# Row selection by indirect-DMA gather instead of one-hot matmuls, with the prologue of the cross-attention kernel reordered around it

A Trainium2 kernel in raw Bass, reviewed for correctness before it was run.

## The reference

~~~python
import numpy as np
import jax
import jax.numpy as jnp
def _softmax(x, axis=-1):
    return jax.nn.softmax(x, axis=axis)
def _gelu(x):
    return jax.nn.gelu(x, approximate=True)
def _silu(x):
    return jax.nn.silu(x)
def _sigmoid(x):
    return jax.nn.sigmoid(x)
def _layernorm(x, axis=-1, eps=1e-05):
    m = jnp.mean(x, axis=axis, keepdims=True)
    v = jnp.var(x, axis=axis, keepdims=True)
    return (x - m) / jnp.sqrt(v + eps)
def _scatter_add(tgt, idx, src, axis=0):
    return tgt.at[idx].add(src)
def _segment_sum(src, seg, n):
    return jax.ops.segment_sum(src, seg, n)
kernel_name = 'mk_xattn_seq_d1_seqx_r2_07db13'
def setup_inputs(seed: int=0):
    np.random.seed(seed)
    _w = jnp.asarray
    def _rec_inputs():
        import jax
        import jax.numpy as jnp
        _rk = jax.random.key(seed)
        x = -7.109e-05 + 0.9999 * jax.random.normal(jax.random.fold_in(_rk, 1), (8, 224, 512), jnp.float32)
        _lenS = 224 - jax.random.randint(jax.random.fold_in(_rk, 7), (8,), 0, max(1, 224 // 4) + 1, jnp.int32)
        _lenS2 = 750 - jax.random.randint(jax.random.fold_in(_rk, 8), (8,), 0, max(1, 750 // 4) + 1, jnp.int32)
        _ctx_1024P = jax.random.normal(jax.random.fold_in(_rk, 11), (8, 16, 512), jnp.float32)
        _ctx_1024c = jax.random.dirichlet(jax.random.fold_in(_rk, 511), 0.3 * jnp.ones((16,), jnp.float32), (8, 750))
        _ctx_1024t = jnp.einsum('bsk,bkd->bsd', _ctx_1024c, _ctx_1024P)
        _ctx_1024t = _ctx_1024t * jax.lax.rsqrt(jnp.mean(jnp.square(_ctx_1024t)) + 1e-12) * 0.953939
        ctx_1024 = -5.72187e-05 + 0.999849 * (_ctx_1024t + 0.3 * jax.random.normal(jax.random.fold_in(_rk, 611), (8, 750, 512), jnp.float32))
        return (x, ctx_1024)
    x, ctx_1024 = _rec_inputs()
    def _L0_xattn_setup():
        import jax, jax.numpy as jnp
        import numpy as np
        TOPK = 10
        NUM_HEADS = 16
        key = jax.random.key(seed)
        ks = jax.random.split(key, 8)
        B, N, S, D = (32, 1024, 1024, 512)
        sc = 1.0 / np.sqrt(D)
        return {'base_hidden': jax.random.normal(ks[0], (B, N, D), jnp.float32), 'scaffold_hidden': jax.random.normal(ks[1], (B, S, D), jnp.float32), 'in_proj_w': jax.random.normal(ks[2], (3 * D, D), jnp.float32) * sc, 'in_proj_b': jax.random.normal(ks[3], (3 * D,), jnp.float32) * 0.02, 'out_w': jax.random.normal(ks[4], (D, D), jnp.float32) * sc, 'out_b': jax.random.normal(ks[5], (D,), jnp.float32) * 0.02, 'score_w': jax.random.normal(ks[6], (1, D), jnp.float32) * sc, 'score_b': jax.random.normal(ks[7], (1,), jnp.float32) * 0.02}
    _L0_xattn_all = _L0_xattn_setup()
    _L0_xattn_in = {k: v for k, v in _L0_xattn_all.items() if k in ('in_proj_w', 'in_proj_b', 'out_w', 'out_b', 'score_w', 'score_b')}
    del _L0_xattn_all
    return {'x': x, 'ctx_1024': ctx_1024, 'L0_xattn_in_proj_w': _L0_xattn_in['in_proj_w'], 'L0_xattn_in_proj_b': _L0_xattn_in['in_proj_b'], 'L0_xattn_out_w': _L0_xattn_in['out_w'], 'L0_xattn_out_b': _L0_xattn_in['out_b'], 'L0_xattn_score_w': _L0_xattn_in['score_w'], 'L0_xattn_score_b': _L0_xattn_in['score_b']}
def reference(x, ctx_1024, L0_xattn_in_proj_w, L0_xattn_in_proj_b, L0_xattn_out_w, L0_xattn_out_b, L0_xattn_score_w, L0_xattn_score_b):
    import jax
    import jax.numpy as jnp
    def _L0_xattn_ref(base_hidden, scaffold_hidden, in_proj_w, in_proj_b, out_w, out_b, score_w, score_b):
        import jax, jax.numpy as jnp
        import numpy as np
        TOPK = 10
        NUM_HEADS = 16
        B, N, D = base_hidden.shape
        H = NUM_HEADS
        dh = D // H
        scores = jnp.einsum('bnd,d->bn', base_hidden, score_w[0]) + score_b[0]
        _, topk_idx = jax.lax.top_k(scores, TOPK)
        sparse_hidden = jnp.take_along_axis(base_hidden, topk_idx[:, :, None], axis=1)
        Wq, Wk, Wv = jnp.split(in_proj_w, 3, axis=0)
        bq, bk, bv = jnp.split(in_proj_b, 3)
        q = (sparse_hidden @ Wq.T + bq).reshape(B, TOPK, H, dh).transpose(0, 2, 1, 3)
        k = (scaffold_hidden @ Wk.T + bk).reshape(B, -1, H, dh).transpose(0, 2, 1, 3)
        v = (scaffold_hidden @ Wv.T + bv).reshape(B, -1, H, dh).transpose(0, 2, 1, 3)
        scale = 1.0 / np.sqrt(dh).astype(np.float32)
        logits = jnp.einsum('bhqd,bhkd->bhqk', q, k) * scale
        attn = jax.nn.softmax(logits, axis=-1)
        o = jnp.einsum('bhqk,bhkd->bhqd', attn, v).transpose(0, 2, 1, 3).reshape(B, TOPK, D)
        attn_out = o @ out_w.T + out_b
        return base_hidden.at[jnp.arange(B)[:, None], topk_idx].set(attn_out)
    x = _L0_xattn_ref(x, ctx_1024, L0_xattn_in_proj_w, L0_xattn_in_proj_b, L0_xattn_out_w, L0_xattn_out_b, L0_xattn_score_w, L0_xattn_score_b)
    return x
_drawn_inputs = setup_inputs
def setup_inputs(seed=0):
    import zlib
    import numpy as np
    out = dict(_drawn_inputs(seed))
    spreads = {}
    factors = {'L0_xattn_in_proj_b': 8.0, 'L0_xattn_out_b': 8.0}
    for name, (base, spread) in spreads.items():
        noise = np.random.default_rng([zlib.crc32(name.encode()), seed]).standard_normal(out[name].shape)
        drawn = base * np.exp(spread * noise) if base else spread * noise
        out[name] = jnp.asarray(drawn.astype(out[name].dtype))
    for name, factor in factors.items():
        out[name] = (out[name] * factor).astype(out[name].dtype)
    return out
~~~

## The kernel before

This version passed the check below.

~~~python
from contextlib import ExitStack
import concourse.bass as bass
from concourse import mybir
F32 = mybir.dt.float32
I32 = mybir.dt.int32
U32 = mybir.dt.uint32
ALU = mybir.AluOpType
ACT = mybir.ActivationFunctionType
AX = mybir.AxisListType
RMAX = bass.bass_isa.ReduceOp.max
B, N, D, S = 8, 224, 512, 750
HEADS, TOPK = 16, 10
DH = D // HEADS
P = 128
DT = D // P
HPT = P // DH
S_T = 6
S_P = S // S_T
BANK_T = S_T // 2
X_P = N // 2
HQ = HEADS * TOPK
GROUPS = [(0, 2), (2, B)]
GB = max(b1 - b0 for b0, b1 in GROUPS)
BQ = B * TOPK
SCALE = float(DH) ** -0.5
LOWEST = -3.4028234663852886e38
QK_STEPS = DT + 1
QK_UNITS = 2 * QK_STEPS
CTX_MAIN = 120
def build(nc, x, ctx_rows, ctx_cols, wq, wk, wv, wo, in_bias, out_b, score_w, score_b, out):
    out_rows = out.rearrange("b n d -> (b n) d")
    x_pairs = x.rearrange("b (p j) d -> p b j d", j=2)
    out_pairs = out.rearrange("b (p j) d -> p b j d", j=2)
    stack = ExitStack()
    with stack:
        def sb(name, shape, dt=F32):
            return stack.enter_context(nc.sbuf_tensor(name, shape, dt))
        def ps(name, shape):
            return stack.enter_context(nc.psum_tensor(name, shape, F32))
        def sem(name):
            return stack.enter_context(nc.semaphore(name))
        x_sb = sb("x_sb", [X_P, B, 2, D])
        wq_sb = sb("wq_sb", [P, DT, D])
        wk_sb = sb("wk_sb", [P, DT, D])
        wv_sb = sb("wv_sb", [P, DT, D])
        wo_sb = sb("wo_sb", [P, DT, D])
        bias_sb = sb("bias_sb", [P, 3, DT])
        out_b_sb = sb("out_b_sb", [BQ, D])
        score_w_sb = sb("score_w_sb", [X_P, D])
        score_b_sb = sb("score_b_sb", [GB, 1])
        ctx_c = [sb(f"ctx_c{n}", [P, DT, S_T, S_P]) for n in range(2)]
        ctx_r = [sb(f"ctx_r{n}", [S_P, S_T, D]) for n in range(2)]
        ident = sb("ident", [P, P])
        ones = sb("ones", [P, P])
        own_batch = sb("own_batch", [GB, GB, TOPK])
        row_base_i = sb("row_base_i", [GB, len(GROUPS)], I32)
        row_base = sb("row_base", [GB, len(GROUPS)])
        row_id_i = sb("row_id_i", [X_P, 2, B], I32)
        row_id = sb("row_id", [X_P, 2, B])
        products = [sb(f"product{j}", [X_P, D]) for j in range(2)]
        scores = sb("scores", [X_P, 2, B])
        score_rows = sb("score_rows", [GB, N])
        score_rest = sb("score_rest", [GB, N])
        top = sb("top", [GB, 16])
        top_idx = sb("top_idx", [GB, 16], U32)
        idx_diag = sb("idx_diag", [GB, len(GROUPS), BQ])
        row_idx = sb("row_idx", [BQ, 1], U32)
        select = [sb(f"select{g}", [X_P, 2, b1 - b0, TOPK]) for g, (b0, b1) in enumerate(GROUPS)]
        picked_T = [sb(f"picked_T{g}", [P, DT, (b1 - b0) * TOPK]) for g, (b0, b1) in enumerate(GROUPS)]
        key_bias = sb("key_bias", [P, DT, P])
        q_diag = [sb(f"q_diag{g}", [P, DT, b1 - b0, HPT, TOPK])
                  for g, (b0, b1) in enumerate(GROUPS)]
        qk = sb("qk", [P, B, QK_STEPS, HQ])
        col_max = sb("col_max", [S_P, HQ])
        all_max = sb("all_max", [S_P, HQ])
        shift = sb("shift", [S_P, HQ])
        probs = [sb(f"probs{n}", [S_P, S_T, HQ]) for n in range(2)]
        prob_sum = [sb(f"prob_sum{n}", [S_P, HQ]) for n in range(2)]
        inv_sum = sb("inv_sum", [P, HQ])
        mix = sb("mix", [P, DT, HEADS, BQ])
        o_T = sb("o_T", [P, DT, BQ])
        y_sb = sb("y_sb", [BQ, D])
        logits_ps = [ps(f"logits_ps{n}", [P, 2, 512]) for n in range(2)]
        mix_ps = [ps(f"mix_ps{n}", [P, 512]) for n in range(2)]
        misc_ps = [ps(f"misc_ps{n}", [P, 512]) for n in range(2)]
        x_in = [sem(f"x_in{b}") for b in range(B)]
        score_w_in, small_in = sem("score_w_in"), sem("small_in")
        wq_in, wk_in, wv_in, wo_in = sem("wq_in"), sem("wk_in"), sem("wv_in"), sem("wo_in")
        ctx_c_in = [sem(f"ctx_c_in{n}") for n in range(2)]
        ctx_r_in = [sem(f"ctx_r_in{n}") for n in range(2)]
        consts_cleared, consts_done, vec_consts = sem("consts_cleared"), sem("consts_done"), sem("vec_consts")
        scored, scores_T, topk_step = sem("scored"), sem("scores_T"), sem("topk_step")
        idx_diag_done, idx_spread, selected = sem("idx_diag_done"), sem("idx_spread"), sem("selected")
        idx_moved, idx_ready = sem("idx_moved"), sem("idx_ready")
        picked_T_ps, picked_T_done = sem("picked_T_ps"), sem("picked_T_done")
        q_ps, q_done = sem("q_ps"), sem("q_done")
        qk_ps, qk_done = sem("qk_ps"), sem("qk_done")
        logits_done, max_done, max_step, shift_done = sem("logits_done"), sem("max_done"), sem("max_step"), sem("shift_done")
        shifted, exp_done, sum_done, den_done = sem("shifted"), sem("exp_done"), sem("sum_done"), sem("den_done")
        inv_done = sem("inv_done")
        mix_ready = [sem(f"mix_ready{n}") for n in range(2)]
        mix_out = [sem(f"mix_out{n}") for n in range(2)]
        o_ps, o_done, y_ps, y_done = sem("o_ps"), sem("o_done"), sem("y_ps"), sem("y_done")
        x_copied, scattered = sem("x_copied"), sem("scattered")
        block = stack.enter_context(nc.Block())
        @block.sync
        def _(sp):
            def load_cols(b, n):
                sp.dma_start(ctx_c[n][:, :, :, :], ctx_cols[b, :, :, :, :]).then_inc(ctx_c_in[n], 16)
            def load_rows(b, n):
                sp.dma_start(ctx_r[n][0:CTX_MAIN, :, :], ctx_rows[b, 0:CTX_MAIN, :, :]).then_inc(ctx_r_in[n], 16)
                sp.dma_start(ctx_r[n][CTX_MAIN:S_P, :, :], ctx_rows[b, CTX_MAIN:S_P, :, :]).then_inc(ctx_r_in[n], 16)
            def load_x(b0, b1):
                for b in range(b0, b1):
                    sp.dma_start(x_sb[:, b, :, :], x_pairs[:, b, :, :]).then_inc(x_in[b], 16)
            def copy_x(b):
                sp.dma_start(out_pairs[:, b, :, :], x_sb[:, b, :, :]).then_inc(x_copied, 16)
            load_x(*GROUPS[0])
            sp.dma_start(wq_sb[:, :, :], wq).then_inc(wq_in, 16)
            sp.dma_start(wk_sb[:, :, :], wk).then_inc(wk_in, 16)
            load_cols(0, 0)
            load_cols(1, 1)
            load_rows(0, 0)
            load_x(*GROUPS[1])
            load_rows(1, 1)
            for b in range(B):
                sp.wait_ge(x_in[b], 16)
            with sp.Fori(0, B // 2 - 1) as i:
                for n in range(2):
                    b = i * 2 + (2 + n)
                    sp.wait_ge(logits_done, i * 2 + (1 + n))
                    load_cols(b, n)
                    sp.wait_ge(mix_ready[1], i * 2 + (1 + n))
                    load_rows(b, n)
                    copy_x(i * 2 + n)
            copy_x(B - 2)
            copy_x(B - 1)
            sp.dma_start(wv_sb[:, :, :], wv).then_inc(wv_in, 16)
            sp.dma_start(wo_sb[:, :, :], wo).then_inc(wo_in, 16)
            sp.wait_ge(scattered, 16)
        @block.gpsimd
        def _(pool):
            pool.memset(ident[:, :], 0.0).then_inc(consts_cleared, 1)
            pool.memset(own_batch[:, :, :], 0.0).then_inc(consts_cleared, 1)
            pool.memset(idx_diag[:, :, :], 0.0).then_inc(consts_done, 1)
            pool.wait_ge(consts_cleared, 2)
            pool.affine_select(out=ident[:, :], in_=ident[:, :], compare_op=ALU.not_equal, fill=1.0,
                               base=0, pattern=[[-1, P]], channel_multiplier=1).then_inc(consts_done, 1)
            pool.affine_select(out=own_batch[:, :, :], in_=own_batch[:, :, :], compare_op=ALU.not_equal, fill=1.0,
                               base=0, pattern=[[-1, GB], [0, TOPK]], channel_multiplier=1).then_inc(consts_done, 1)
            pool.iota(row_base_i[:, :], pattern=[[GROUPS[1][0] * N, len(GROUPS)]], base=0, channel_multiplier=N)\
                .then_inc(consts_done, 1)
            pool.iota(row_id_i[:, :, :], pattern=[[1, 2], [N, B]], base=0, channel_multiplier=2).then_inc(consts_done, 1)
            for b in range(B):
                if b in (GROUPS[0][0], GROUPS[1][0]):
                    pool.wait_ge(qk_done, QK_UNITS if b < GROUPS[1][0] else 2 * QK_UNITS)
                pool.wait_ge(max_done, b + 1)
                pool.wait_ge(shifted, b)
                pool.tensor_tensor(col_max[:, :], col_max[:, :], qk[0:S_P, b, DT, :], ALU.add).then_inc(max_step, 1)
                pool.wait_ge(max_step, b * 2 + 1)
                pool.partition_all_reduce(all_max[:, :], col_max[:, :], S_P, RMAX).then_inc(max_step, 1)
                pool.wait_ge(max_step, b * 2 + 2)
                pool.tensor_tensor(shift[:, :], qk[0:S_P, b, DT, :], all_max[:, :], ALU.subtract).then_inc(shift_done, 1)
            pool.wait_ge(x_copied, 16 * B)
            pool.wait_ge(idx_ready, 1)
            pool.wait_ge(y_done, 1)
            pool.indirect_dma_start(out=out_rows, out_offset=bass.IndirectOffsetOnAxis(ap=row_idx[:, 0:1], axis=0),
                                    in_=y_sb[:, :], in_offset=None).then_inc(scattered, 16)
        @block.scalar
        def _(act):
            act.dma_start(score_w_sb[:, :], score_w.broadcast_to([X_P, D])).then_inc(score_w_in, 16)
            act.dma_start(score_b_sb[:, :], score_b.broadcast_to([GB, 1])).then_inc(small_in, 16)
            act.dma_start(bias_sb[:, :, :], in_bias).then_inc(small_in, 16)
            act.dma_start(out_b_sb[:, :], out_b.broadcast_to([BQ, D])).then_inc(small_in, 16)
            def copy_queries(g):
                b0, b1 = GROUPS[g]
                act.wait_ge(picked_T_ps, g + 1)
                nc.scalar.activation(picked_T[g][:, :, :], misc_ps[1][:, 0:DT * (b1 - b0) * TOPK]
                                     .rearrange("p (t q) -> p t q", t=DT), ACT.Copy).then_inc(picked_T_done, 1)
                for u in range(QK_UNITS):
                    step, half = u // 2, u % 2
                    act.wait_ge(qk_ps, g * QK_UNITS + u + 1)
                    nc.scalar.activation(
                        qk[:, b0:b1, step, half * (HQ // 2):(half + 1) * (HQ // 2)].rearrange("p b (e c) -> p e b c", e=2),
                        misc_ps[u % 2][:, 0:HQ // 2 * (b1 - b0)].rearrange("p (e b c) -> p e b c", e=2, b=b1 - b0),
                        ACT.Copy).then_inc(qk_done, 1)
            def exponential(b, n):
                act.wait_ge(shifted, b + 1)
                nc.scalar.activation(probs[n][:, :, :], probs[n][:, :, :], ACT.Exp, scale=SCALE).then_inc(exp_done, 1)
            copy_queries(0)
            exponential(0, 0)
            exponential(1, 1)
            copy_queries(1)
            with act.Fori(1, B // 2) as i:
                exponential(i * 2, 0)
                exponential(i * 2 + 1, 1)
        @block.vector
        def _(dve):
            def score(b):
                dve.wait_ge(x_in[b], 16)
                for j in range(2):
                    if b:
                        dve.wait_ge(scored, 2 * b + j - 1)
                    nc.vector.tensor_tensor_reduce(
                        out=products[j][:, :], in0=x_sb[:, b, j, :], in1=score_w_sb[:, :], scale=1.0, scalar=0.0,
                        op0=ALU.mult, op1=ALU.add, accum_out=scores[:, j, b:b + 1]).then_inc(scored, 1)
            def choose(g):
                b0, b1 = GROUPS[g]
                nb = b1 - b0
                steps = [0]
                def link(ins):
                    steps[0] += 1
                    ins.then_inc(topk_step, 1)
                    dve.wait_ge(topk_step, 6 * g + steps[0])
                dve.wait_ge(scores_T, g + 1)
                link(nc.vector.tensor_scalar(
                    score_rows[0:nb, :].rearrange("b (p j) -> b j p", j=2),
                    logits_ps[1][0:nb, 0, 0:N].rearrange("b (j p) -> b j p", j=2), score_b_sb[0:nb, 0:1], None, ALU.add))
                link(nc.vector.max(top[0:nb, 0:8], score_rows[0:nb, :]))
                link(nc.vector.max_index(top_idx[0:nb, 0:8], top[0:nb, 0:8], score_rows[0:nb, :]))
                link(nc.vector.match_replace(score_rest[0:nb, :], top[0:nb, 0:8], score_rows[0:nb, :], LOWEST))
                link(nc.vector.max(top[0:nb, 8:16], score_rest[0:nb, :]))
                link(nc.vector.max_index(top_idx[0:nb, 8:16], top[0:nb, 8:16], score_rest[0:nb, :]))
                nc.vector.scalar_tensor_tensor(
                    out=idx_diag[0:nb, g, b0 * TOPK:b1 * TOPK].rearrange("p (b q) -> p b q", q=TOPK),
                    in0=top_idx[0:nb, 0:TOPK].unsqueeze(1).broadcast_to([nb, nb, TOPK]),
                    scalar=row_base[0:nb, g:g + 1], in1=own_batch[0:nb, 0:nb, :], op0=ALU.add, op1=ALU.mult)\
                    .then_inc(idx_diag_done, 1)
                dve.wait_ge(idx_spread, g + 1)
                nc.vector.tensor_tensor(
                    select[g][:, :, :, :],
                    logits_ps[1][0:X_P, 1, 0:nb * TOPK].rearrange("p (b q) -> p b q", q=TOPK)
                    .unsqueeze(1).broadcast_to([X_P, 2, nb, TOPK]),
                    row_id[:, :, b0:b1].unsqueeze(3).broadcast_to([X_P, 2, nb, TOPK]), ALU.is_equal).then_inc(selected, 1)
            def move_idx():
                dve.wait_ge(idx_moved, 1)
                nc.vector.tensor_copy(row_idx[:, :], logits_ps[1][0:BQ, 0, 0:1]).then_inc(idx_ready, 1)
            def spread_queries(g):
                b0, b1 = GROUPS[g]
                nb = b1 - b0
                dve.wait_ge(q_ps, g + 1)
                for h in range(HPT):
                    rows = slice(h * DH, (h + 1) * DH)
                    last = nc.vector.tensor_tensor(
                        q_diag[g][rows, :, :, h, :],
                        misc_ps[0][rows, 0:DT * nb * TOPK].rearrange("p (t b q) -> p t b q", t=DT, b=nb),
                        bias_sb[rows, 0, :].unsqueeze(2).unsqueeze(3).broadcast_to([DH, DT, nb, TOPK]), ALU.add)
                last.then_inc(q_done, 1)
            def tiles(n):
                return logits_ps[n][0:S_P, :, 0:BANK_T * HQ].rearrange("p k (t c) -> p k t c", t=BANK_T)
            def find_max(b, n):
                dve.wait_ge(logits_done, b + 1)
                nc.vector.tensor_reduce(col_max[:, :], tiles(n).rearrange("p k t c -> p c k t"), AX.XY, ALU.max)\
                    .then_inc(max_done, 1)
            def subtract_max(b, n, waits_mix):
                dve.wait_ge(shift_done, b + 1)
                if waits_mix:
                    dve.wait_ge(mix_ready[1], b - 1)
                nc.vector.tensor_tensor(
                    probs[n][:, :, :].rearrange("p (k t) c -> p k t c", k=2), tiles(n),
                    shift[:, :].unsqueeze(1).unsqueeze(2).broadcast_to([S_P, 2, BANK_T, HQ]), ALU.add)\
                    .then_inc(shifted, 1)
            def sum_probs(b, n, waits_den):
                dve.wait_ge(exp_done, b + 1)
                if waits_den:
                    dve.wait_ge(den_done, b - 1)
                nc.vector.tensor_reduce(prob_sum[n][:, :], probs[n][:, :, :].rearrange("p t c -> p c t"), AX.X, ALU.add)\
                    .then_inc(sum_done, 1)
            def invert(b):
                dve.wait_ge(den_done, b + 1)
                if not isinstance(b, int) or b:
                    dve.wait_ge(mix_out[1], b)
                nc.vector.reciprocal(inv_sum[:, :], misc_ps[0][:, 0:HQ]).then_inc(inv_done, 1)
            def normalise(b, half):
                dve.wait_ge(inv_done, b + 1)
                dve.wait_ge(mix_ready[half], b + 1)
                nc.vector.tensor_tensor(
                    mix[:, 2 * half:2 * half + 2, :, bass.ds(b * TOPK, TOPK)],
                    mix_ps[half][:, 0:2 * HQ].rearrange("p (t h q) -> p t h q", t=2, h=HEADS),
                    inv_sum[:, :].rearrange("p (h q) -> p h q", h=HEADS).unsqueeze(1).broadcast_to([P, 2, HEADS, TOPK]),
                    ALU.mult).then_inc(mix_out[half], 1)
            def batch(b, n, waits=True):
                find_max(b, n)
                invert(b - 1)
                normalise(b - 1, 0)
                subtract_max(b, n, waits)
                normalise(b - 1, 1)
                sum_probs(b, n, waits)
            def finish_heads(k, c0, c1):
                dve.wait_ge(o_ps, k + 1)
                nc.vector.tensor_tensor(
                    o_T[:, :, c0:c1], misc_ps[1][:, 0:DT * (c1 - c0)].rearrange("p (t q) -> p t q", t=DT),
                    bias_sb[:, 2, :].unsqueeze(2).broadcast_to([P, DT, c1 - c0]), ALU.add).then_inc(o_done, 1)
            def finish_output():
                dve.wait_ge(y_ps, 1)
                nc.vector.tensor_tensor(y_sb[:, :], logits_ps[0][0:BQ, 0, :], out_b_sb[:, :], ALU.add).then_inc(y_done, 1)
            for g in range(len(GROUPS)):
                nc.vector.memset(q_diag[g][:, :, :, :, :], 0.0).then_inc(vec_consts, 1)
            nc.vector.memset(ones[:, :], 1.0).then_inc(vec_consts, 1)
            dve.wait_ge(consts_done, 5)
            nc.vector.tensor_copy(row_base[:, :], row_base_i[:, :]).then_inc(vec_consts, 1)
            nc.vector.tensor_copy(row_id[:, :, :], row_id_i[:, :, :]).then_inc(vec_consts, 1)
            dve.wait_ge(vec_consts, 5)
            dve.wait_ge(score_w_in, 16)
            score(0)
            score(1)
            dve.wait_ge(small_in, 48)
            choose(0)
            nc.vector.tensor_copy(key_bias[:, :, :], bias_sb[:, 1, :].unsqueeze(2).broadcast_to([P, DT, P]))\
                .then_inc(vec_consts, 1)
            spread_queries(0)
            find_max(0, 0)
            subtract_max(0, 0, False)
            sum_probs(0, 0, False)
            score(2)
            find_max(1, 1)
            score(3)
            subtract_max(1, 1, False)
            score(4)
            sum_probs(1, 1, False)
            score(5)
            score(6)
            invert(0)
            normalise(0, 0)
            score(7)
            normalise(0, 1)
            choose(1)
            invert(1)
            normalise(1, 0)
            normalise(1, 1)
            move_idx()
            spread_queries(1)
            find_max(2, 0)
            subtract_max(2, 0, True)
            sum_probs(2, 0, True)
            with dve.Fori(1, B // 2 - 1) as i:
                batch(i * 2 + 1, 1)
                batch(i * 2 + 2, 0)
            batch(B - 1, 1)
            finish_heads(0, 0, BQ - TOPK)
            invert(B - 1)
            normalise(B - 1, 0)
            normalise(B - 1, 1)
            finish_heads(1, BQ - TOPK, BQ)
            finish_output()
        @block.tensor
        def _(pe):
            def transpose_scores(g):
                b0, b1 = GROUPS[g]
                pe.wait_ge(scored, 2 * b1)
                if g:
                    pe.wait_ge(shifted, 2)
                for j in range(2):
                    last = nc.tensor.transpose(logits_ps[1][0:b1 - b0, 0, j * X_P:(j + 1) * X_P],
                                               scores[:, j, b0:b1], ident[0:X_P, 0:X_P])
                last.then_inc(scores_T, 1)
            def spread_idx(g):
                b0, b1 = GROUPS[g]
                pe.wait_ge(idx_diag_done, g + 1)
                nc.tensor.matmul(logits_ps[1][0:X_P, 1, 0:(b1 - b0) * TOPK], ones[0:b1 - b0, 0:X_P],
                                 idx_diag[0:b1 - b0, g, b0 * TOPK:b1 * TOPK], start=True, stop=True).then_inc(idx_spread, 1)
            def move_idx():
                for g, (b0, b1) in enumerate(GROUPS):
                    last = nc.tensor.matmul(logits_ps[1][0:BQ, 0, 0:1], idx_diag[0:b1 - b0, g, :], ones[0:b1 - b0, 0:1],
                                            start=(g == 0), stop=(g == 1))
                last.then_inc(idx_moved, 1)
            def pick(g):
                b0, b1 = GROUPS[g]
                nq = (b1 - b0) * TOPK
                pe.wait_ge(selected, g + 1)
                if g:
                    pe.wait_ge(qk_done, g * QK_UNITS)
                for b in range(b0, b1):
                    for t in range(DT):
                        c = t * nq + (b - b0) * TOPK
                        for j in range(2):
                            for h in range(HPT):
                                rows = slice(h * DH, (h + 1) * DH)
                                last = nc.tensor.matmul(
                                    misc_ps[1][rows, c:c + TOPK], x_sb[:, b, j, t * P + h * DH:t * P + (h + 1) * DH],
                                    select[g][:, j, b - b0, :], start=(j == 0), stop=(j == 1), skip_group_check=True)
                last.then_inc(picked_T_ps, 1)
            def project_queries(g):
                b0, b1 = GROUPS[g]
                nq = (b1 - b0) * TOPK
                pe.wait_ge(picked_T_done, g + 1)
                if g:
                    pe.wait_ge(inv_done, 2)
                for e in range(DT):
                    for t in range(DT):
                        for h in range(HPT):
                            last = nc.tensor.matmul(
                                misc_ps[0][h * DH:(h + 1) * DH, e * nq:(e + 1) * nq],
                                wq_sb[:, t, e * P + h * DH:e * P + (h + 1) * DH],
                                picked_T[g][:, t, :], start=(t == 0), stop=(t == DT - 1), skip_group_check=True)
                last.then_inc(q_ps, 1)
            def fold_keys(g):
                w = HPT * TOPK * (GROUPS[g][1] - GROUPS[g][0])
                pe.wait_ge(q_done, g + 1)
                for u in range(QK_UNITS):
                    step, half = u // 2, u % 2
                    if u >= 2:
                        pe.wait_ge(qk_done, g * QK_UNITS + u - 1)
                    for k in range(2):
                        e = 2 * half + k
                        keys = wk_sb[:, e, step * P:(step + 1) * P] if step < DT else key_bias[:, e, :]
                        last = nc.tensor.matmul(misc_ps[u % 2][:, k * w:(k + 1) * w], keys,
                                                q_diag[g][:, e, :, :, :].rearrange("p b h q -> p (b h q)"),
                                                start=True, stop=True)
                    last.then_inc(qk_ps, 1)
            def logits(b, n, use, waits_slot):
                pe.wait_ge(ctx_c_in[n], use * 16 + 16)
                if waits_slot:
                    pe.wait_ge(shifted, b - 1)
                for t in range(S_T):
                    for f in range(DT):
                        last = nc.tensor.matmul(
                            logits_ps[n][0:S_P, t // BANK_T, (t % BANK_T) * HQ:(t % BANK_T + 1) * HQ],
                            ctx_c[n][:, f, t, :], qk[:, b, f, :], start=(f == 0), stop=(f == DT - 1))
                last.then_inc(logits_done, 1)
            def weigh(b, n, use):
                pe.wait_ge(ctx_r_in[n], use * 32 + 32)
                pe.wait_ge(exp_done, b + 1)
                for half in range(2):
                    if not isinstance(b, int) or b:
                        pe.wait_ge(mix_out[half], b)
                    for f in range(2):
                        for t in range(S_T):
                            c = (2 * half + f) * P
                            last = nc.tensor.matmul(mix_ps[half][:, f * HQ:(f + 1) * HQ], ctx_r[n][:, t, c:c + P],
                                                    probs[n][:, t, :], start=(t == 0), stop=(t == S_T - 1))
                    last.then_inc(mix_ready[half], 1)
                    if half == 0:
                        pe.wait_ge(sum_done, b + 1)
                        if not isinstance(b, int) or b:
                            pe.wait_ge(inv_done, b)
                        nc.tensor.matmul(misc_ps[0][:, 0:HQ], ones[0:S_P, :], prob_sum[n][:, :],
                                         start=True, stop=True).then_inc(den_done, 1)
            def project_values(k, b0, b1):
                for half in range(2):
                    pe.wait_ge(mix_out[half], b1)
                w = (b1 - b0) * TOPK
                if k:
                    pe.wait_ge(o_done, k)
                for e in range(DT):
                    for t in range(DT):
                        for h in range(HPT):
                            c = e * P + h * DH
                            last = nc.tensor.matmul(misc_ps[1][h * DH:(h + 1) * DH, e * w:(e + 1) * w],
                                                    wv_sb[:, t, c:c + DH], mix[:, t, e * HPT + h, b0 * TOPK:b1 * TOPK],
                                                    start=(t == 0), stop=(t == DT - 1), skip_group_check=True)
                last.then_inc(o_ps, 1)
            def project_output():
                pe.wait_ge(o_done, 2)
                for e in range(DT):
                    last = nc.tensor.matmul(logits_ps[0][0:BQ, 0, :], o_T[:, e, :], wo_sb[:, e, :],
                                            start=(e == 0), stop=(e == DT - 1))
                last.then_inc(y_ps, 1)
            pe.wait_ge(consts_done, 5)
            pe.wait_ge(vec_consts, 3)
            transpose_scores(0)
            spread_idx(0)
            pick(0)
            pe.wait_ge(wq_in, 16)
            project_queries(0)
            pe.wait_ge(wk_in, 16)
            pe.wait_ge(vec_consts, 6)
            fold_keys(0)
            pe.wait_ge(qk_done, QK_UNITS)
            logits(0, 0, 0, False)
            logits(1, 1, 0, False)
            weigh(0, 0, 0)
            transpose_scores(1)
            weigh(1, 1, 0)
            spread_idx(1)
            pick(1)
            move_idx()
            project_queries(1)
            fold_keys(1)
            pe.wait_ge(qk_done, 2 * QK_UNITS)
            pe.wait_ge(idx_ready, 1)
            logits(2, 0, 1, True)
            with pe.Fori(1, B // 2 - 1) as i:
                logits(i * 2 + 1, 1, i, True)
                weigh(i * 2, 0, i)
                logits(i * 2 + 2, 0, i + 1, True)
                weigh(i * 2 + 1, 1, i)
            logits(B - 1, 1, B // 2 - 1, True)
            weigh(B - 2, 0, B // 2 - 1)
            pe.wait_ge(wv_in, 16)
            project_values(0, 0, B - 1)
            weigh(B - 1, 1, B // 2 - 1)
            project_values(1, B - 1, B)
            pe.wait_ge(wo_in, 16)
            project_output()
def kernel(x, ctx_1024, L0_xattn_in_proj_w, L0_xattn_in_proj_b, L0_xattn_out_w, L0_xattn_out_b,
           L0_xattn_score_w, L0_xattn_score_b):
    import numpy as np
    import concourse.bacc as bacc
    from concourse.bass_utils import run_bass_kernel_spmd
    ctx = np.asarray(ctx_1024)
    in_w = np.asarray(L0_xattn_in_proj_w)
    def in_major(w):
        return w.reshape(D, DT, P).transpose(2, 1, 0)
    arrays = {
        "x": np.asarray(x),
        "ctx_rows": ctx.reshape(B, S_P, S_T, D),
        "ctx_cols": ctx.reshape(B, S_P, S_T, DT, P).transpose(0, 4, 3, 2, 1),
        "wq": in_major(in_w[0:D]),
        "wk": in_w[D:2 * D].reshape(DT, P, D).transpose(1, 0, 2),
        "wv": in_major(in_w[2 * D:3 * D]),
        "wo": in_major(np.asarray(L0_xattn_out_w)),
        "in_bias": np.asarray(L0_xattn_in_proj_b).reshape(3, DT, P).transpose(2, 0, 1),
        "out_b": np.asarray(L0_xattn_out_b).reshape(1, D),
        "score_w": np.asarray(L0_xattn_score_w).reshape(1, D),
        "score_b": np.asarray(L0_xattn_score_b).reshape(1, 1),
    }
    nc = bacc.Bacc("TRN2", target_bir_lowering=False, num_devices=1)
    feeds, args = {}, []
    for name, a in arrays.items():
        a = np.ascontiguousarray(a)
        feeds[name + "_dram"] = a
        args.append(nc.dram_tensor(name + "_dram", a.shape, mybir.dt.from_np(a.dtype), kind="ExternalInput").ap())
    out = nc.dram_tensor("out_dram", (B, N, D), F32, kind="ExternalOutput").ap()
    build(nc, *args, out)
    return run_bass_kernel_spmd(nc, [feeds], core_ids=[0]).results[0]["out_dram"]
~~~

## The change

The kernel now fetches the top-k rows of `x` straight from DRAM with an indirect DMA per batch group and transposes them on the tensor engine. This replaces building one-hot selectors and multiplying them with `x_sb`. Score transposes and index moves go to `logits_ps[0]`, the second group's top-k work is folded in around batches 0 and 1, and bulk loads are held back until each gather has landed. Small bias loads get separate semaphores, the query projection uses full 128-wide matmuls, and dummy matmuls keep the tensor engine's clock up while it waits.

~~~diff
--- before.py
+++ after.py
@@ -25,10 +25,12 @@
 SCALE = float(DH) ** -0.5
 LOWEST = -3.4028234663852886e38
 QK_STEPS = DT + 1
 QK_UNITS = 2 * QK_STEPS
+WARM_SCORES, WARM_CHOICE, WARM_GATHER = 12, 10, 12
 CTX_MAIN = 120
 def build(nc, x, ctx_rows, ctx_cols, wq, wk, wv, wo, in_bias, out_b, score_w, score_b, out):
+    x_rows = x.rearrange("b n d -> (b n) d")
     out_rows = out.rearrange("b n d -> (b n) d")
     x_pairs = x.rearrange("b (p j) d -> p b j d", j=2)
     out_pairs = out.rearrange("b (p j) d -> p b j d", j=2)
     stack = ExitStack()
@@ -54,20 +56,18 @@
         ones = sb("ones", [P, P])
         own_batch = sb("own_batch", [GB, GB, TOPK])
         row_base_i = sb("row_base_i", [GB, len(GROUPS)], I32)
         row_base = sb("row_base", [GB, len(GROUPS)])
-        row_id_i = sb("row_id_i", [X_P, 2, B], I32)
-        row_id = sb("row_id", [X_P, 2, B])
         products = [sb(f"product{j}", [X_P, D]) for j in range(2)]
         scores = sb("scores", [X_P, 2, B])
         score_rows = sb("score_rows", [GB, N])
         score_rest = sb("score_rest", [GB, N])
         top = sb("top", [GB, 16])
         top_idx = sb("top_idx", [GB, 16], U32)
         idx_diag = sb("idx_diag", [GB, len(GROUPS), BQ])
-        row_idx = sb("row_idx", [BQ, 1], U32)
-        select = [sb(f"select{g}", [X_P, 2, b1 - b0, TOPK]) for g, (b0, b1) in enumerate(GROUPS)]
-        picked_T = [sb(f"picked_T{g}", [P, DT, (b1 - b0) * TOPK]) for g, (b0, b1) in enumerate(GROUPS)]
+        row_idx = [sb(f"row_idx{g}", [b1 * TOPK, 1], U32) for g, (b0, b1) in enumerate(GROUPS)]
+        picked = [sb(f"picked{g}", [b1 * TOPK, D]) for g, (b0, b1) in enumerate(GROUPS)]
+        picked_T = [sb(f"picked_T{g}", [P, DT, b1 * TOPK]) for g, (b0, b1) in enumerate(GROUPS)]
         key_bias = sb("key_bias", [P, DT, P])
         q_diag = [sb(f"q_diag{g}", [P, DT, b1 - b0, HPT, TOPK])
                   for g, (b0, b1) in enumerate(GROUPS)]
         qk = sb("qk", [P, B, QK_STEPS, HQ])
@@ -83,16 +83,16 @@
         logits_ps = [ps(f"logits_ps{n}", [P, 2, 512]) for n in range(2)]
         mix_ps = [ps(f"mix_ps{n}", [P, 512]) for n in range(2)]
         misc_ps = [ps(f"misc_ps{n}", [P, 512]) for n in range(2)]
         x_in = [sem(f"x_in{b}") for b in range(B)]
-        score_w_in, small_in = sem("score_w_in"), sem("small_in")
+        score_w_in, score_b_in, bias_in, out_b_in = sem("score_w_in"), sem("score_b_in"), sem("bias_in"), sem("out_b_in")
         wq_in, wk_in, wv_in, wo_in = sem("wq_in"), sem("wk_in"), sem("wv_in"), sem("wo_in")
         ctx_c_in = [sem(f"ctx_c_in{n}") for n in range(2)]
         ctx_r_in = [sem(f"ctx_r_in{n}") for n in range(2)]
         consts_cleared, consts_done, vec_consts = sem("consts_cleared"), sem("consts_done"), sem("vec_consts")
         scored, scores_T, topk_step = sem("scored"), sem("scores_T"), sem("topk_step")
-        idx_diag_done, idx_spread, selected = sem("idx_diag_done"), sem("idx_spread"), sem("selected")
-        idx_moved, idx_ready = sem("idx_moved"), sem("idx_ready")
+        idx_diag_done, idx_moved, idx_ready = sem("idx_diag_done"), sem("idx_moved"), sem("idx_ready")
+        gathered = [sem(f"gathered{g}") for g in range(len(GROUPS))]
         picked_T_ps, picked_T_done = sem("picked_T_ps"), sem("picked_T_done")
         q_ps, q_done = sem("q_ps"), sem("q_done")
         qk_ps, qk_done = sem("qk_ps"), sem("qk_done")
         logits_done, max_done, max_step, shift_done = sem("logits_done"), sem("max_done"), sem("max_step"), sem("shift_done")
@@ -117,12 +117,15 @@
                 sp.dma_start(out_pairs[:, b, :, :], x_sb[:, b, :, :]).then_inc(x_copied, 16)
             load_x(*GROUPS[0])
             sp.dma_start(wq_sb[:, :, :], wq).then_inc(wq_in, 16)
             sp.dma_start(wk_sb[:, :, :], wk).then_inc(wk_in, 16)
+            load_x(GROUPS[1][0], GROUPS[1][0] + 2)
+            sp.wait_ge(gathered[0], 16)
             load_cols(0, 0)
             load_cols(1, 1)
+            load_x(GROUPS[1][0] + 2, B)
             load_rows(0, 0)
-            load_x(*GROUPS[1])
+            sp.wait_ge(gathered[1], 16)
             load_rows(1, 1)
             for b in range(B):
                 sp.wait_ge(x_in[b], 16)
             with sp.Fori(0, B // 2 - 1) as i:
@@ -149,9 +152,14 @@
             pool.affine_select(out=own_batch[:, :, :], in_=own_batch[:, :, :], compare_op=ALU.not_equal, fill=1.0,
                                base=0, pattern=[[-1, GB], [0, TOPK]], channel_multiplier=1).then_inc(consts_done, 1)
             pool.iota(row_base_i[:, :], pattern=[[GROUPS[1][0] * N, len(GROUPS)]], base=0, channel_multiplier=N)\
                 .then_inc(consts_done, 1)
-            pool.iota(row_id_i[:, :, :], pattern=[[1, 2], [N, B]], base=0, channel_multiplier=2).then_inc(consts_done, 1)
+            def gather(g):
+                pool.wait_ge(idx_ready, g + 1)
+                pool.indirect_dma_start(out=picked[g][:, :], out_offset=None, in_=x_rows,
+                                        in_offset=bass.IndirectOffsetOnAxis(ap=row_idx[g][:, 0:1], axis=0))\
+                    .then_inc(gathered[g], 16)
+            gather(0)
             for b in range(B):
                 if b in (GROUPS[0][0], GROUPS[1][0]):
                     pool.wait_ge(qk_done, QK_UNITS if b < GROUPS[1][0] else 2 * QK_UNITS)
                 pool.wait_ge(max_done, b + 1)
@@ -160,23 +168,23 @@
                 pool.wait_ge(max_step, b * 2 + 1)
                 pool.partition_all_reduce(all_max[:, :], col_max[:, :], S_P, RMAX).then_inc(max_step, 1)
                 pool.wait_ge(max_step, b * 2 + 2)
                 pool.tensor_tensor(shift[:, :], qk[0:S_P, b, DT, :], all_max[:, :], ALU.subtract).then_inc(shift_done, 1)
+                if b == 0:
+                    gather(1)
             pool.wait_ge(x_copied, 16 * B)
-            pool.wait_ge(idx_ready, 1)
             pool.wait_ge(y_done, 1)
-            pool.indirect_dma_start(out=out_rows, out_offset=bass.IndirectOffsetOnAxis(ap=row_idx[:, 0:1], axis=0),
+            pool.indirect_dma_start(out=out_rows, out_offset=bass.IndirectOffsetOnAxis(ap=row_idx[1][:, 0:1], axis=0),
                                     in_=y_sb[:, :], in_offset=None).then_inc(scattered, 16)
         @block.scalar
         def _(act):
             act.dma_start(score_w_sb[:, :], score_w.broadcast_to([X_P, D])).then_inc(score_w_in, 16)
-            act.dma_start(score_b_sb[:, :], score_b.broadcast_to([GB, 1])).then_inc(small_in, 16)
-            act.dma_start(bias_sb[:, :, :], in_bias).then_inc(small_in, 16)
-            act.dma_start(out_b_sb[:, :], out_b.broadcast_to([BQ, D])).then_inc(small_in, 16)
+            act.dma_start(score_b_sb[:, :], score_b.broadcast_to([GB, 1])).then_inc(score_b_in, 16)
+            act.dma_start(bias_sb[:, :, :], in_bias).then_inc(bias_in, 16)
             def copy_queries(g):
                 b0, b1 = GROUPS[g]
                 act.wait_ge(picked_T_ps, g + 1)
-                nc.scalar.activation(picked_T[g][:, :, :], misc_ps[1][:, 0:DT * (b1 - b0) * TOPK]
+                nc.scalar.activation(picked_T[g][:, :, :], misc_ps[1][:, 0:DT * b1 * TOPK]
                                      .rearrange("p (t q) -> p t q", t=DT), ACT.Copy).then_inc(picked_T_done, 1)
                 for u in range(QK_UNITS):
                     step, half = u // 2, u % 2
                     act.wait_ge(qk_ps, g * QK_UNITS + u + 1)
@@ -187,8 +195,9 @@
             def exponential(b, n):
                 act.wait_ge(shifted, b + 1)
                 nc.scalar.activation(probs[n][:, :, :], probs[n][:, :, :], ACT.Exp, scale=SCALE).then_inc(exp_done, 1)
             copy_queries(0)
+            act.dma_start(out_b_sb[:, :], out_b.broadcast_to([BQ, D])).then_inc(out_b_in, 16)
             exponential(0, 0)
             exponential(1, 1)
             copy_queries(1)
             with act.Fori(1, B // 2) as i:
@@ -214,9 +223,9 @@
                     dve.wait_ge(topk_step, 6 * g + steps[0])
                 dve.wait_ge(scores_T, g + 1)
                 link(nc.vector.tensor_scalar(
                     score_rows[0:nb, :].rearrange("b (p j) -> b j p", j=2),
-                    logits_ps[1][0:nb, 0, 0:N].rearrange("b (j p) -> b j p", j=2), score_b_sb[0:nb, 0:1], None, ALU.add))
+                    logits_ps[0][0:nb, 0, 0:N].rearrange("b (j p) -> b j p", j=2), score_b_sb[0:nb, 0:1], None, ALU.add))
                 link(nc.vector.max(top[0:nb, 0:8], score_rows[0:nb, :]))
                 link(nc.vector.max_index(top_idx[0:nb, 0:8], top[0:nb, 0:8], score_rows[0:nb, :]))
                 link(nc.vector.match_replace(score_rest[0:nb, :], top[0:nb, 0:8], score_rows[0:nb, :], LOWEST))
                 link(nc.vector.max(top[0:nb, 8:16], score_rest[0:nb, :]))
@@ -225,17 +234,11 @@
                     out=idx_diag[0:nb, g, b0 * TOPK:b1 * TOPK].rearrange("p (b q) -> p b q", q=TOPK),
                     in0=top_idx[0:nb, 0:TOPK].unsqueeze(1).broadcast_to([nb, nb, TOPK]),
                     scalar=row_base[0:nb, g:g + 1], in1=own_batch[0:nb, 0:nb, :], op0=ALU.add, op1=ALU.mult)\
                     .then_inc(idx_diag_done, 1)
-                dve.wait_ge(idx_spread, g + 1)
-                nc.vector.tensor_tensor(
-                    select[g][:, :, :, :],
-                    logits_ps[1][0:X_P, 1, 0:nb * TOPK].rearrange("p (b q) -> p b q", q=TOPK)
-                    .unsqueeze(1).broadcast_to([X_P, 2, nb, TOPK]),
-                    row_id[:, :, b0:b1].unsqueeze(3).broadcast_to([X_P, 2, nb, TOPK]), ALU.is_equal).then_inc(selected, 1)
-            def move_idx():
-                dve.wait_ge(idx_moved, 1)
-                nc.vector.tensor_copy(row_idx[:, :], logits_ps[1][0:BQ, 0, 0:1]).then_inc(idx_ready, 1)
+            def move_idx(g):
+                dve.wait_ge(idx_moved, g + 1)
+                nc.vector.tensor_copy(row_idx[g][:, :], logits_ps[0][0:GROUPS[g][1] * TOPK, 1, 0:1]).then_inc(idx_ready, 1)
             def spread_queries(g):
                 b0, b1 = GROUPS[g]
                 nb = b1 - b0
                 dve.wait_ge(q_ps, g + 1)
@@ -291,45 +294,47 @@
                 nc.vector.tensor_tensor(
                     o_T[:, :, c0:c1], misc_ps[1][:, 0:DT * (c1 - c0)].rearrange("p (t q) -> p t q", t=DT),
                     bias_sb[:, 2, :].unsqueeze(2).broadcast_to([P, DT, c1 - c0]), ALU.add).then_inc(o_done, 1)
             def finish_output():
+                dve.wait_ge(out_b_in, 16)
                 dve.wait_ge(y_ps, 1)
                 nc.vector.tensor_tensor(y_sb[:, :], logits_ps[0][0:BQ, 0, :], out_b_sb[:, :], ALU.add).then_inc(y_done, 1)
             for g in range(len(GROUPS)):
                 nc.vector.memset(q_diag[g][:, :, :, :, :], 0.0).then_inc(vec_consts, 1)
             nc.vector.memset(ones[:, :], 1.0).then_inc(vec_consts, 1)
-            dve.wait_ge(consts_done, 5)
+            dve.wait_ge(consts_done, 4)
             nc.vector.tensor_copy(row_base[:, :], row_base_i[:, :]).then_inc(vec_consts, 1)
-            nc.vector.tensor_copy(row_id[:, :, :], row_id_i[:, :, :]).then_inc(vec_consts, 1)
-            dve.wait_ge(vec_consts, 5)
+            dve.wait_ge(vec_consts, 4)
             dve.wait_ge(score_w_in, 16)
             score(0)
             score(1)
-            dve.wait_ge(small_in, 48)
+            dve.wait_ge(score_b_in, 16)
             choose(0)
+            move_idx(0)
+            dve.wait_ge(bias_in, 16)
             nc.vector.tensor_copy(key_bias[:, :, :], bias_sb[:, 1, :].unsqueeze(2).broadcast_to([P, DT, P]))\
                 .then_inc(vec_consts, 1)
             spread_queries(0)
+            score(2)
+            score(3)
+            score(4)
+            score(5)
             find_max(0, 0)
+            score(6)
+            score(7)
             subtract_max(0, 0, False)
             sum_probs(0, 0, False)
-            score(2)
+            choose(1)
             find_max(1, 1)
-            score(3)
+            invert(0)
+            move_idx(1)
+            normalise(0, 0)
             subtract_max(1, 1, False)
-            score(4)
+            normalise(0, 1)
             sum_probs(1, 1, False)
-            score(5)
-            score(6)
-            invert(0)
-            normalise(0, 0)
-            score(7)
-            normalise(0, 1)
-            choose(1)
             invert(1)
             normalise(1, 0)
             normalise(1, 1)
-            move_idx()
             spread_queries(1)
             find_max(2, 0)
             subtract_max(2, 0, True)
             sum_probs(2, 0, True)
@@ -344,42 +349,36 @@
             finish_heads(1, BQ - TOPK, BQ)
             finish_output()
         @block.tensor
         def _(pe):
+            def keep_warm(n):
+                for _ in range(n):
+                    nc.tensor.matmul(mix_ps[1][:, 0:P], ones[:, :], ones[:, :], start=True, stop=True)
             def transpose_scores(g):
                 b0, b1 = GROUPS[g]
                 pe.wait_ge(scored, 2 * b1)
                 if g:
-                    pe.wait_ge(shifted, 2)
+                    pe.wait_ge(shifted, 1)
                 for j in range(2):
-                    last = nc.tensor.transpose(logits_ps[1][0:b1 - b0, 0, j * X_P:(j + 1) * X_P],
+                    last = nc.tensor.transpose(logits_ps[0][0:b1 - b0, 0, j * X_P:(j + 1) * X_P],
                                                scores[:, j, b0:b1], ident[0:X_P, 0:X_P])
                 last.then_inc(scores_T, 1)
-            def spread_idx(g):
-                b0, b1 = GROUPS[g]
+            def move_idx(g):
                 pe.wait_ge(idx_diag_done, g + 1)
-                nc.tensor.matmul(logits_ps[1][0:X_P, 1, 0:(b1 - b0) * TOPK], ones[0:b1 - b0, 0:X_P],
-                                 idx_diag[0:b1 - b0, g, b0 * TOPK:b1 * TOPK], start=True, stop=True).then_inc(idx_spread, 1)
-            def move_idx():
-                for g, (b0, b1) in enumerate(GROUPS):
-                    last = nc.tensor.matmul(logits_ps[1][0:BQ, 0, 0:1], idx_diag[0:b1 - b0, g, :], ones[0:b1 - b0, 0:1],
-                                            start=(g == 0), stop=(g == 1))
+                for k in range(g + 1):
+                    b0, b1 = GROUPS[k]
+                    last = nc.tensor.matmul(logits_ps[0][0:GROUPS[g][1] * TOPK, 1, 0:1],
+                                            idx_diag[0:b1 - b0, k, 0:GROUPS[g][1] * TOPK], ones[0:b1 - b0, 0:1],
+                                            start=(k == 0), stop=(k == g))
                 last.then_inc(idx_moved, 1)
-            def pick(g):
-                b0, b1 = GROUPS[g]
-                nq = (b1 - b0) * TOPK
-                pe.wait_ge(selected, g + 1)
+            def transpose_picked(g):
+                nq = GROUPS[g][1] * TOPK
+                pe.wait_ge(gathered[g], 16)
                 if g:
                     pe.wait_ge(qk_done, g * QK_UNITS)
-                for b in range(b0, b1):
-                    for t in range(DT):
-                        c = t * nq + (b - b0) * TOPK
-                        for j in range(2):
-                            for h in range(HPT):
-                                rows = slice(h * DH, (h + 1) * DH)
-                                last = nc.tensor.matmul(
-                                    misc_ps[1][rows, c:c + TOPK], x_sb[:, b, j, t * P + h * DH:t * P + (h + 1) * DH],
-                                    select[g][:, j, b - b0, :], start=(j == 0), stop=(j == 1), skip_group_check=True)
+                for t in range(DT):
+                    last = nc.tensor.transpose(misc_ps[1][:, t * nq:(t + 1) * nq], picked[g][:, t * P:(t + 1) * P],
+                                               ident[0:nq, 0:nq])
                 last.then_inc(picked_T_ps, 1)
             def project_queries(g):
                 b0, b1 = GROUPS[g]
                 nq = (b1 - b0) * TOPK
@@ -387,13 +386,10 @@
                 if g:
                     pe.wait_ge(inv_done, 2)
                 for e in range(DT):
                     for t in range(DT):
-                        for h in range(HPT):
-                            last = nc.tensor.matmul(
-                                misc_ps[0][h * DH:(h + 1) * DH, e * nq:(e + 1) * nq],
-                                wq_sb[:, t, e * P + h * DH:e * P + (h + 1) * DH],
-                                picked_T[g][:, t, :], start=(t == 0), stop=(t == DT - 1), skip_group_check=True)
+                        last = nc.tensor.matmul(misc_ps[0][:, e * nq:(e + 1) * nq], wq_sb[:, t, e * P:(e + 1) * P],
+                                                picked_T[g][:, t, b0 * TOPK:b1 * TOPK], start=(t == 0), stop=(t == DT - 1))
                 last.then_inc(q_ps, 1)
             def fold_keys(g):
                 w = HPT * TOPK * (GROUPS[g][1] - GROUPS[g][0])
                 pe.wait_ge(q_done, g + 1)
@@ -417,9 +413,9 @@
                         last = nc.tensor.matmul(
                             logits_ps[n][0:S_P, t // BANK_T, (t % BANK_T) * HQ:(t % BANK_T + 1) * HQ],
                             ctx_c[n][:, f, t, :], qk[:, b, f, :], start=(f == 0), stop=(f == DT - 1))
                 last.then_inc(logits_done, 1)
-            def weigh(b, n, use):
+            def weigh(b, n, use, between=None):
                 pe.wait_ge(ctx_r_in[n], use * 32 + 32)
                 pe.wait_ge(exp_done, b + 1)
                 for half in range(2):
                     if not isinstance(b, int) or b:
@@ -435,8 +431,10 @@
                         if not isinstance(b, int) or b:
                             pe.wait_ge(inv_done, b)
                         nc.tensor.matmul(misc_ps[0][:, 0:HQ], ones[0:S_P, :], prob_sum[n][:, :],
                                          start=True, stop=True).then_inc(den_done, 1)
+                        if between is not None:
+                            move_idx(between)
             def project_values(k, b0, b1):
                 for half in range(2):
                     pe.wait_ge(mix_out[half], b1)
                 w = (b1 - b0) * TOPK
@@ -455,31 +453,32 @@
                 for e in range(DT):
                     last = nc.tensor.matmul(logits_ps[0][0:BQ, 0, :], o_T[:, e, :], wo_sb[:, e, :],
                                             start=(e == 0), stop=(e == DT - 1))
                 last.then_inc(y_ps, 1)
-            pe.wait_ge(consts_done, 5)
+            pe.wait_ge(consts_done, 4)
             pe.wait_ge(vec_consts, 3)
+            keep_warm(WARM_SCORES)
             transpose_scores(0)
-            spread_idx(0)
-            pick(0)
+            keep_warm(WARM_CHOICE)
+            move_idx(0)
+            keep_warm(WARM_GATHER)
+            transpose_picked(0)
             pe.wait_ge(wq_in, 16)
             project_queries(0)
             pe.wait_ge(wk_in, 16)
-            pe.wait_ge(vec_consts, 6)
+            pe.wait_ge(vec_consts, 5)
             fold_keys(0)
             pe.wait_ge(qk_done, QK_UNITS)
             logits(0, 0, 0, False)
             logits(1, 1, 0, False)
-            weigh(0, 0, 0)
             transpose_scores(1)
+            weigh(0, 0, 0, between=1)
             weigh(1, 1, 0)
-            spread_idx(1)
-            pick(1)
-            move_idx()
+            transpose_picked(1)
             project_queries(1)
             fold_keys(1)
             pe.wait_ge(qk_done, 2 * QK_UNITS)
-            pe.wait_ge(idx_ready, 1)
+            pe.wait_ge(idx_ready, 2)
             logits(2, 0, 1, True)
             with pe.Fori(1, B // 2 - 1) as i:
                 logits(i * 2 + 1, 1, i, True)
                 weigh(i * 2, 0, i)
~~~

## The check

The check is the build for the chip, then a run in the instruction-level simulator with its race detector on. The run must end, and the outputs must be finite and agree with the reference within bounds. The ways it can end:

A. it passes
B. a data race: two accesses to the same memory (SBUF, PSUM or DRAM) that nothing orders, a PSUM bank conflict among them
C. a semaphore race: a wait that different increments can meet, or an increment or clear that is not ordered with a wait and can change what the wait sees
D. deadlock or hang: instructions wait on each other for ever, whether the build finds the cycle, the simulator stops, or the run times out
E. NaN or inf turns up in an output or on the way
F. wrong values: finite, but they differ from the reference by more than the check allows
G. a read of memory that was never written or still holds another tile's data, or an access out of bounds
H. the build refuses the kernel: no space, an operand or instruction that the hardware rules do not allow, or a check of the builder such as low-precision accumulation
I. the chip stops the program with an error

## The review, before the run

**`logits_ps[0]`, bank 0.** Up to `logits(2)` it is now written by `transpose_scores(0)`, `logits(0)`, `transpose_scores(1)` and `logits(2)`.
- `choose(0)` reads it before `idx_diag_done` 1. PE waits for that in `move_idx(0)`, ahead of `logits(0)`.
- `transpose_scores(1)` waits `shifted` 1. That increment comes from `subtract_max(0)`, the last reader of batch 0's logits.
- `choose(1)`'s read ends before `idx_diag_done` 2, which PE awaits in `move_idx(1)`, well before `logits(2)`.

**`logits_ps[0]`, bank 1.** This is the place that deserves the least trust.
- PE's `move_idx(0)` writes `[0:20, 1, 0:1]`, and DVE copies it out and raises `idx_ready` to 1. Pool waits for that, gathers, and PE waits `gathered[0]` before anything leading to `logits(0)`. The chain is complete.
- `move_idx(1)` runs inside `weigh(0, 0, 0, between=1)`, and PE already holds `shifted` 1. The copy-out is covered by `pe.wait_ge(idx_ready, 2)` before `logits(2)`.
- The accumulation starts at `k == 0` and stops at `k == g`, and no other group is open in the bank. Row 0 of `idx_diag` is zero beyond column 20, and row 1 is zero below it. The sum therefore gives 80 correct indices.

**Other PSUM.**
- `keep_warm` writes `mix_ps[1]`, which nothing reads before `weigh(0)` restarts it. `ones` is covered by `vec_consts` 3.
- `transpose_picked` fills 4·80 = 320 of 512 columns of `misc_ps[1]`. For group 1 it waits `qk_done` 10, so ACT has drained the bank.
- `project_queries(1)` waits `inv_done` 2 before overwriting `misc_ps[0]`. Its accumulation groups are sequential, so dropping `skip_group_check` is sound.

**Semaphore counts.**
- `consts_done`: memset, two affine selects and one iota give 4, and every wait is 4.
- `vec_consts`: two `q_diag` memsets, `ones` and `row_base` give 4, and `key_bias` makes 5. PE waits 5 before `fold_keys`.
- `scored` reaches 16 before `subtract_max(0)`.
- `score_b_in`, `bias_in` and `out_b_in` each have one DMA and one wait of 16 ahead of first use.

**Deadlock.**
- SP holds `load_rows(1, 1)` for `gathered[1]`, but `weigh(0)` needs only `load_rows(0, 0)`, issued earlier.
- `gathered[1]` needs `idx_ready` 2, then `idx_moved` 2, then `idx_diag_done` 2, then `scores_T` 2. The last needs `shifted` 1 and scores 0–7. None of these depends on batch 1's context rows.
- Pool blocks in `gather(1)` after raising `shift_done` 1, so `subtract_max(0)` can proceed. DVE's `move_idx(1)` precedes `subtract_max(1)`, which is the first step to need Pool's batch 1.
- DVE's `invert(0)` needs `den_done` 1. PE issues that matmul before its own `move_idx(1)`.

**Reordered DVE code.**
- `find_max(1, 1)` overwrites `col_max` only after `subtract_max(0)` has waited `shift_done` 1, so Pool's reads are finished.
- `choose(1)` overwrites `top_idx` after the `idx_moved` 1 wait, which follows `choose(0)`'s last read.
- `invert(1)` follows both `normalise(0, …)` calls and waits `mix_out[1]` 1.

**Layouts.**
- `picked[1]` has 80 rows, including group 0 again. `picked_T[1]` is sliced `b0 * TOPK:b1 * TOPK`, which is 20:80.
- `row_base` is 448·g + 224·p, so indices stay below 1792, the row count of `x_rows`.
- `wq_sb[:, t, e*P:(e+1)*P]` yields output rows in the order the old 32-wide pieces produced. The final scatter uses the 80-entry `row_idx[1]`.

**Uninitialised reads.** Every gathered row is written before its transpose, and `ones` and `ident` are whole. Group 0 transposes only score columns 0–1.

**Space.** SBUF comes to about 200,056 bytes per partition, up from roughly 196,400. The Trainium skill's SBUF page puts the usable amount on trn2 at about 208 KiB (212,992 bytes), so it fits. PSUM stays at eight banks.

**Numerics.** The gather is exact, and index sums below 1792 are exact in fp32.

Chances: A 0.88, B 0.04, C 0.01, D 0.02, E 0.005, F 0.015, G 0.01, H 0.015, I 0.005.

Forecast: A

## The result

The version passed the check.

## Why

The pass is the only result shown for this version; no part was run alone. The orderings below are read from the code, and the alternatives are not run.

**Scratch in `logits_ps[0]`, bank 0.** Both logits calls come before `transpose_scores(1)`, as they did in the old order, but DVE now runs `choose(1)` before `find_max(1, 1)`, so `logits_ps[1]` still holds batch 1's unread logits at that point. The scratch therefore moved to `logits_ps[0]`, and `pe.wait_ge(shifted, 1)` is met only by `subtract_max(0, 0, False)`, the last reader of batch 0's logits. Leaving the scratch in `logits_ps[1]` would have overwritten logits that `find_max(1, 1)` had not yet read.

**The new value of that wait.** DVE runs `choose(1)` before `subtract_max(1, 1, False)`. PE stands in `transpose_scores(1)`, ahead of the transposes that raise `scores_T` to 2. With the old wait for `shifted` 2, PE would wait for a subtraction that lies behind `choose(1)`, and `choose(1)` would wait for PE.

**Scratch in bank 1.** PE's `move_idx(g)` writes it and DVE copies it into `row_idx[g]`, raising `idx_ready`. Pool waits `idx_ready` at `g + 1`, gathers, and PE waits `pe.wait_ge(gathered[g], 16)`. That orders the copy before `logits(0, …)` for group 0. For group 1, `pe.wait_ge(idx_ready, 2)` before `logits(2, 0, 1, True)` says it again directly.

**Nested index move.** `transpose_scores(1)` stands before `weigh(0, 0, 0, between=1)`. Inside `weigh`, PE waits `idx_diag_done` 2, which needs `choose(1)` and so `scores_T` 2. With the old order, PE would wait inside `weigh` for a transpose that came later in its own stream.

**Pool's second gather.** Pool raises `shift_done` 1 and then stops in `gather(1)`. DVE runs `move_idx(1)` before `subtract_max(1, 1, False)`, the first DVE step that needs Pool's batch 1. With those two swapped, DVE would wait for `shift_done` 2 while Pool waited for `idx_ready` 2.

**Held loads.** SP stops at `sp.wait_ge(gathered[0], 16)` before `load_cols(0, 0)`. Gather 0 needs `score(0)`, `score(1)`, `choose(0)`, the score transposes and index moves of group 0, the early constants and the score weights and bias. The `x` batches among these are loaded earlier, and none of the rest comes from a held load. SP's second stop holds `load_rows(1, 1)` and everything after it in SP's stream, none of which gather 1 needs.

**Counts.** `consts_done` lost one iota and reaches 4. `vec_consts` lost `row_id` and reaches 4, then 5 with `key_bias`. A wait left at the old 5 or 6 would never have been met.

**Numbers.** `move_idx(1)` adds two products whose nonzero columns do not meet: 0 to 19 and 20 to 79. Each sum is one row index below 1792, exact in fp32. `picked_T[1]` holds all 80 queries, and `project_queries` takes `b0 * TOPK:b1 * TOPK`, the 60 that belong to group 1.

The run does not settle which waits are redundant, the margin to the error bound, or whether the change makes the kernel faster.

## On a chip

A simulator pass says nothing of what the 12, 10 and 12 warm-up matmuls bring. The Trainium skill's page on TensorE describes a clock gate driven by a free-running activity window of about 3.4 µs, so the benefit varies with phase and would have to be timed on a chip. No chip run is shown.

## The review in hindsight

The forecast was right. What decided it was following each scratch region of `logits_ps[0]` from writer to last reader to next writer, then tracing what `gathered[1]` depends on. The review saw that Pool's stop in `gather(1)` comes after `shift_done` 1, and that DVE's `move_idx(1)` comes before `subtract_max(1)`. Those two facts rule out the likeliest cycle. Its choice of bank 1 as the least trusted place was sensible, because no PE wait on `idx_ready` precedes `logits(0, …)`, and the chain the review followed runs through Pool and a DMA.

There is one real gap. The deadlock section covers SP's stop on `gathered[1]` and passes over `sp.wait_ge(gathered[0], 16)`, which holds far more: both `load_cols`, the last `x` batches and `load_rows(0, 0)`. It is safe because the only loads gather 0 needs are `x` batches 0 and 1 and the score weights and bias, none of which is held, and its other inputs are early constants and steps that need no held load. The review did not close it with a line.

It also did not point out that the lowered wait `shifted` 1 is required: the old value would have been a cycle with `choose(1)`.

## What to carry to other kernels

When work moves earlier in a multi-engine schedule, recheck which buffer is free at the new place and whether the increment that meets each old wait still comes, in the other engine's code, before anything that depends on the waiter. A wait that was right in the old order can turn into a cycle, and scratch space that was idle can be live. When an instruction that raises a semaphore is removed, recount every wait on that semaphore. When loads are held behind a computed result, list what that result needs and confirm that none of it is among the held loads.
